# A change to a kernel

A Trainium2 kernel in raw Bass. Each change is traced through the code before it is run; then its result is given, and at the end why.

## The inputs

From the reference program:

~~~python
kernel_name = 'mk_adj_preln_d1_adj_r2_a1190a'
_drawn_inputs = setup_inputs
def setup_inputs(seed: int=0):
    np.random.seed(seed)
    _w = jnp.asarray
    def _rec_inputs():
        import jax
        import jax.numpy as jnp
        _gk = jax.random.key(seed)
        x = -0.0005207 + 1.001 * jax.random.normal(jax.random.fold_in(_gk, 1), (4096, 128), jnp.float32)
        _a = jax.random.bernoulli(jax.random.fold_in(_gk, 2), 0.00195312, (4096, 4096))
        _a = jnp.logical_or(_a, jnp.eye(4096, dtype=bool))
        _af = _a.astype(jnp.float32)
        _af = _af * jax.random.uniform(jax.random.fold_in(_gk, 3), (4096, 4096), jnp.float32, 0.05, 1)
        adj = _af
        return (x, adj)
    x, adj = _rec_inputs()
    def _L0_gnn_setup():
        import jax, jax.numpy as jnp
        import numpy as np
        D_IN = 128
        D_ATTN = 64
        STEPS = 2
        TOP_P = 0.9
        TAU = 1.0
        LN_EPS = 1e-05
        N_NODES = 4096
        def _top_p_attention(X, W1, W2, W3):
            q = X @ W1.T @ W2.T
            k = X @ W3.T
            logits = q @ k.T / TAU
            probs = jax.nn.softmax(logits, axis=-1)
            idx = jnp.argsort(-probs, axis=-1)
            sp = jnp.take_along_axis(probs, idx, axis=-1)
            cs = jnp.cumsum(sp, axis=-1)
            keep_sorted = cs - sp < TOP_P
            rows = jnp.arange(probs.shape[0])[:, None]
            mask = jnp.zeros(probs.shape, dtype=bool).at[rows, idx].set(keep_sorted)
            A = probs * mask
            return A / jnp.maximum(A.sum(-1, keepdims=True), 1e-12)
        key = jax.random.key(seed)
        ks = jax.random.split(key, 8)
        N, d, da, steps = (N_NODES, D_IN, D_ATTN, STEPS)
        X = jax.random.normal(ks[0], (N, d), dtype=jnp.float32)
        S = jax.random.uniform(ks[1], (N, N), dtype=jnp.float32)
        W1 = jax.random.normal(ks[2], (da, d), dtype=jnp.float32) / np.sqrt(d)
        W2 = jax.random.normal(ks[3], (da, da), dtype=jnp.float32) / np.sqrt(da)
        W3 = jax.random.normal(ks[4], (da, d), dtype=jnp.float32) / np.sqrt(d)
        U1 = jax.random.normal(ks[5], (steps, d, d), dtype=jnp.float32) / np.sqrt(d)
        U2 = jax.random.normal(ks[6], (steps, d, d), dtype=jnp.float32) / np.sqrt(d)
        ln_g = jnp.ones((d,), dtype=jnp.float32)
        ln_b = jnp.zeros((d,), dtype=jnp.float32)
        return {'X': X, 'S': S, 'W1': W1, 'W2': W2, 'W3': W3, 'U1': U1, 'U2': U2, 'ln_g': ln_g, 'ln_b': ln_b}
    _L0_gnn_all = _L0_gnn_setup()
    _L0_gnn_in = {k: v for k, v in _L0_gnn_all.items() if k in ('W1', 'W2', 'W3', 'U1', 'U2', 'ln_g', 'ln_b')}
    del _L0_gnn_all
    return {'x': x, 'adj': adj, 'L0_gnn_W1': _L0_gnn_in['W1'], 'L0_gnn_W2': _L0_gnn_in['W2'], 'L0_gnn_W3': _L0_gnn_in['W3'], 'L0_gnn_U1': _L0_gnn_in['U1'], 'L0_gnn_U2': _L0_gnn_in['U2'], 'L0_gnn_ln_g': _L0_gnn_in['ln_g'], 'L0_gnn_ln_b': _L0_gnn_in['ln_b']}
def setup_inputs(seed=0):
    import zlib
    import numpy as np
    out = dict(_drawn_inputs(seed))
    spreads = {'L0_gnn_ln_g': (1.0, 0.2), 'L0_gnn_ln_b': (0.0, 0.1)}
    factors = {}
    for name, (base, spread) in spreads.items():
        noise = np.random.default_rng([zlib.crc32(name.encode()), seed]).standard_normal(out[name].shape)
        drawn = base * np.exp(spread * noise) if base else spread * noise
        out[name] = jnp.asarray(drawn.astype(out[name].dtype))
    for name, factor in factors.items():
        out[name] = (out[name] * factor).astype(out[name].dtype)
    return out
~~~

## The kernel

This version passes the check below. Parts that the changes do not touch are left out, as marked.

~~~python
import math
from contextlib import ExitStack
import concourse.bass as bass
from concourse import mybir
F32 = mybir.dt.float32
BF16 = mybir.dt.bfloat16
I32 = mybir.dt.int32
U8 = mybir.dt.uint8
ALU = mybir.AluOpType
ACT = mybir.ActivationFunctionType
AX = mybir.AxisListType
P = 128
STEPS = 2
TOP_P = 0.9
LN_EPS = 1e-5
BANK = 512
BISECTIONS = 42
ROUND = 4e-6
GUESSES = (2, 3)
PASSES = (2, 3)
FIT = (((1036.006, 31.52957, 187.3382, 12.39108, -1976.677), (0.2168218, 2.57589, 0.1679492, -29.09772),
        (0.3511833, 0.5193884, -165.1593), (0.03148887, -11.18061), (936.4665,)),
# ... lines 23 to 28 stand in the diff
FEW = 30.0
LOWEST = -60.0
PIECES = 16
ROUNDS = 5
def program(nc, x, adj, adj_t, w1, w2_t, w3_t, u1_t, u2_t, ln_g, ln_b, eye, out):
    _, NT, D = x.shape
    N = NT * P
    DA = w1.shape[0]
    LN2 = math.log(2.0)
    LOG_SCALE, LOG_SHIFT = LN2 * 2.0 ** -23, (0.043 - 127) * LN2
    LOG_NODES = math.log(N / math.sqrt(2 * math.pi))
    PAIRS = NT // 2
    CHUNK = 2 * BANK
    BUFS = 4
    NC = N // CHUNK
    NB = N // BANK
    JC = 4
    AB = 4
# ... lines 47 to 50 left out
    xs_dram = nc.dram_tensor("x_shifted", [P, NT, D], F32, kind="Internal").ap()
    z_dram = nc.dram_tensor("z_sum", [P, NT, D], F32, kind="Internal").ap()
    def tiled(ap):
        return ap.rearrange("(t p) d -> p t d", p=P)
    with ExitStack() as ctx:
        def sb(name, shape, dt=F32):
            return ctx.enter_context(nc.sbuf_tensor(name, shape, dt))
        def sem(name):
            return ctx.enter_context(nc.semaphore(name))
        ps_logits = ctx.enter_context(nc.psum_tensor("ps_logits", [P, 2, CHUNK], F32))
        ps_turn = ctx.enter_context(nc.psum_tensor("ps_turn", [P, 2, BANK], F32))
        ps_att = ctx.enter_context(nc.psum_tensor("ps_att", [P, BANK], F32))
        ps_adj = ctx.enter_context(nc.psum_tensor("ps_adj", [P, BANK], F32))
        xa = sb("xa", [P, NT, D])
# ... lines 65 to 72 stand in the diff
        adj_out_t = sb("adj_out_t", [P, 2 * P])
        fin = sb("fin", [P, 2, 2, 2 * D])
        z_base = fin[:, 0, :, D:2 * D]
        z_pair = sb("z_pair", [P, 2, D])
        eye_sb = sb("eye_sb", [P, P])
        root = sb("root", [P, 1])
        wq2 = sb("wq2", [D, 2, DA])
        wk2 = sb("wk2", [D, 2, DA])
        u_eye = sb("u_eye", [D, 2, 2 * D])
        u_last = sb("u_last", [D, 2, D])
        row_inv = sb("row_inv", [P, NT])
        kept_inv = sb("kept_inv", [P, NT])
        kept = sb("kept", [P, NT])
        chunk_max = sb("chunk_max", [P, NC])
        neg_max = sb("neg_max", [P, BUFS])
        stat = sb("stat", [P, 6, NT])
        moment = sb("moment", [P, 3 * NT])
        model = sb("model", [P, 10, NT])
# ... lines 91 to 97 stand in the diff
        tests = sb("tests", [P, 12])
        flags = sb("flags", [P, 4])
        below = sb("below", [P, N])
        unused = sb("unused", [P, N], U8)
        q_spread = below[0:DA, 0:N // 2].bitcast(BF16)
        w1_sb = below[0:DA, 0:D]
        w2t_sb = below[0:DA, D:D + DA]
        MOST = NT - 2
        EARLY = NT - BUFS
# ... lines 107 to 116 stand in the diff
        window_sum = sb("window_sum", [P, 1 + 8 * ROUNDS])
        window_tmp = sb("window_tmp", [P, 8 * ROUNDS])
        bad = sb("bad", [P, 32])
        bad_t = sb("bad_t", [P, 32])
        bad_any = sb("bad_any", [P, 8])
        raw = sb("raw", [P, BUFS, 4])
        half_mass = sb("half_mass", [P, BUFS, 2])
        mass_of = sb("mass_of", [P, BUFS])
        expo = sb("expo", [P, BUFS, 4])
        point = sb("point", [P, BUFS, 4])
        top_of = sb("top_of", [P, BUFS])
        g = sb("g", [P, BUFS, 20])
        row_tmp = sb("row_tmp", [P, 2])
        row_sum = sb("row_sum", [P, NT])
        minus_one = sb("minus_one", [P, 1])
        minus_half = sb("minus_half", [P, 1])
# ... lines 133 to 142 stand in the diff
        centred = sem("centred")
        squared = sem("squared")
        var_ready = sem("var_ready")
        rooted = sem("rooted")
        normed = sem("normed")
        consts = sem("consts")
        wq_ready = sem("wq_ready")
        w_ready = sem("w_ready")
# ... lines 151 to 161 stand in the diff
        exp_ready = sem("exp_ready")
        masked = sem("masked")
        kept_ready = sem("kept_ready")
        gram_ready = sem("gram_ready")
        gram_copied = sem("gram_copied")
        half_ready = sem("half_ready")
        half_copied = sem("half_copied")
        key_gram_ready = sem("key_gram_ready")
        key_gram_copied = sem("key_gram_copied")
        key_sum_ready = sem("key_sum_ready")
        spread_ready = sem("spread_ready")
        spread_used = sem("spread_used")
        moments_ready = sem("moments_ready")
        moments_copied = sem("moments_copied")
# ... lines 176 to 212 left out
        norm_parts = ((z_early, EARLY, slice(0, EARLY)), (z_last[:], BUFS, slice(EARLY, NT)))
# ... lines 214 to 221 left out
        guess_count = {one: i + 1 for i, one in enumerate(guess_order)}
# ... lines 223 to 228 left out
        def _(sp):
            for g in range(NB):
                sp.dma_start(xa[:, bass.ts(g, G), :], x[:, bass.ts(g, G), :]).then_inc(loaded_x[g], 16)
            for b, u_t in enumerate((u2_t, u1_t)):
# ... lines 233 to 236 left out
            def load_adj(step, p, chunks):
                n = AC * (PAIRS * step + p)
                for c in chunks:
                    src = adj_t[p, :, bass.ts(c, JC), :]
# ... lines 241 to 243 left out
            def rows(ap, p):
                return ap[:, bass.ts(p, 2), :]
            def store(step, p):
                sp.wait_ge(z_ready, PAIRS * step + p + 1)
                sp.dma_start(rows(z_dram, p), z_pair[:]).then_inc(stored, 16)
                if step == 0:
                    sp.dma_start(rows(xa_dram, p), fin[:, 0, :, D:2 * D]).then_inc(stored, 16)
                    sp.dma_start(rows(xf_dram, p), fin[:, 1, :, D:2 * D]).then_inc(stored, 16)
            def load_base(p):
                if p > 0:
                    sp.wait_ge(z_ready, PAIRS + p)
                sp.dma_start(z_base, rows(z_dram, p)).then_inc(z_base_loaded, 16)
            def final_loads():
                sp.wait_ge(x_saved, 16)
                sp.wait_ge(logits_ready, STEPS * NT * NC)
                sp.dma_start(x_out, xs_dram).then_inc(x_out_loaded, 16)
                sp.dma_start(gain, ln_g.unsqueeze(0).to_broadcast([P, D])).then_inc(gain_loaded, 16)
            for step in range(STEPS):
# ... lines 262 to 276 left out
                if step == 0:
# ... lines 278 to 280 left out
                    sp.dma_start(xf[:, 0:MOST, :], xf_dram[:, 0:MOST, :]).then_inc(xf_most_loaded, 16)
                    sp.wait_ge(att_done, PAIRS)
                    sp.dma_start(xa[:, 0:MOST, :], xa_dram[:, 0:MOST, :]).then_inc(xa_most_loaded, 16)
                    store(0, PAIRS - 1)
                    sp.wait_ge(stored, stored_before(1, 0))
                    sp.dma_start(xa[:, MOST:NT, :], xa_dram[:, MOST:NT, :]).then_inc(xa_last_loaded, 16)
                    sp.dma_start(xf[:, MOST:NT, :], xf_dram[:, MOST:NT, :]).then_inc(xf_last_loaded, 16)
            sp.wait_ge(turn_full, fill_of_turn(1, NT - BUFS) + NB)
            sp.wait_ge(stored, stored_before(1, PAIRS - 2))
            sp.dma_start(z_early, z_dram[:, 0:EARLY, :]).then_inc(z_early_loaded, 16)
            for half, (_, _, tiles) in enumerate(norm_parts):
                sp.wait_ge(final_ready, half + 1)
                sp.dma_start(tiled(out)[:, tiles, :], x_out[:, tiles, :]).then_inc(out_stored, 16)
            sp.wait_ge(out_stored, 32)
        @block.tensor
        def _(pe):
            pe.wait_ge(loaded_w, 16 * 5)
            for half in range(2):
                mm = pe.matmul(ps_att[:, half * DA:(half + 1) * DA], w1_sb, w2t_sb, start=True, stop=True)
            mm.then_inc(wq_ready, 1)
            def build_qk(step):
                for g in range(NB):
                    n = NB * step + g
                    if step == 0:
                        pe.wait_ge(normed, g + 1)
                    if step == 0 and g == 0:
                        pe.wait_ge(w_ready, 1)
                    if step == 1 and g == 0:
                        pe.wait_ge(xa_most_loaded, 16)
                        pe.wait_ge(turn_free, FILLS)
                    if step == 1 and g == NB - 1:
# ... lines 312 to 318 stand in the diff
                        product(n - 1)
                mm.then_inc(gram_ready, 1)
                product(NB * step + NB - 1)
            def gram_of_keys(step):
                pe.wait_ge(gram_copied, step + 1)
                pe.matmul(ps_adj[:, 0:DA], gram[:], wk2[:, 0, :], start=True, stop=True).then_inc(half_ready, 1)
                pe.wait_ge(half_copied, step + 1)
                pe.matmul(ps_adj[0:DA, DA:2 * DA], wk2[:, 0, :], gram_half[:], start=True, stop=True)\
                    .then_inc(key_gram_ready, 1)
            def moments_of(step):
# ... lines 329 to 342 stand in the diff
                                   start=True, stop=True)
                mm.then_inc(moments_ready, 1)
            def turn_x(step, g):
                n = NB * step + g
                if n >= 2:
                    pe.wait_ge(xt_copied, n - 1)
                for j in range(BANK // P):
                    mm = pe.transpose(ps_turn[:, g % 2, j * P:(j + 1) * P], xa[:, 4 * g + j, :], eye_sb[:])
                mm.then_inc(xt_ready, 1)
# ... lines 352 to 358 stand in the diff
                mm.then_inc(qk_ready, 1)
            def logits_of(step, t, chunks=range(NC)):
                for c in chunks:
                    n = NC * NT * step + NC * t + c
# ... lines 363 to 372 stand in the diff
                pe.wait_ge(turn_free, fill_of_turn(step, t) + f + 1)
                for j in range(G * f, G * f + G):
                    mm = pe.matmul(ps_att[:, half], xa[:, j, :], probs_t[:, j, half], start=(j == 0), stop=(j == NT - 1))
                return mm
            def turn(step, t, behind=lambda f: None):
                base = fill_of_turn(step, t)
                buf = t % BUFS
                pe.wait_ge(masked, NT * step + t + 1)
                for f in range(NB):
                    if f >= 2:
                        behind(f - 2)
                    if base + f >= 2:
                        pe.wait_ge(turn_free, base + f - 1)
                    for j in range(BANK // P):
                        blk = BANK // P * f + j
                        mm = pe.transpose(ps_turn[:, f % 2, j * P:(j + 1) * P], bufs[:, buf, blk * P:(blk + 1) * P],
                                          eye_sb[:])
                    mm.then_inc(turn_full, 1)
            def att_product(step, p, tiles):
# ... lines 392 to 395 left out
                for j in tiles:
                    mm = pe.matmul(ps_att[:, 0:2 * P], xa[:, j, :], probs_t[:, j, :], start=(j == 0), stop=(j == NT - 1))
                if NT - 1 in tiles:
                    mm.then_inc(att_done, 1)
            def adj_product(step, p, chunks):
                n = PAIRS * step + p
                xf_in = xa if step == 0 else xf
                for c in chunks:
# ... lines 404 to 406 left out
                    for j in range(JC):
                        mm = pe.matmul(ps_adj[:, 0:2 * P], xf_in[:, JC * c + j, :], adj_buf[:, c % AB, j, :],
                                       start=(c == 0 and j == 0), stop=False, skip_group_check=True)
                    mm.then_inc(adj_used, 1)
                if AC - 1 not in chunks:
                    return
                for tile in range(2):
                    mm = pe.matmul(ps_adj[:, tile * P:(tile + 1) * P], xf_in[:, 2 * p + tile, :], eye_sb[:], start=False,
                                   stop=(tile == 1), skip_group_check=True)
                mm.then_inc(adj_done, 1)
            def finish(step, p):
                n = PAIRS * step + p
                base = fill_of_finish(step, p)
                width = 2 * D if step == 0 else D
                for b, (src, ready) in enumerate(((att_t, att_copied), (adj_out_t, adj_copied))):
                    pe.wait_ge(ready, n + 1)
                    pe.wait_ge(turn_free, base + b - 1)
                    for tile in range(2):
                        mm = pe.matmul(ps_turn[:, b, tile * 2 * D:tile * 2 * D + width], src[:, tile * P:(tile + 1) * P],
                                       (u_eye if step == 0 else u_last)[:, b, :], start=True, stop=True)
                    mm.then_inc(turn_full, 1)
            for step in range(STEPS):
# ... lines 429 to 436 stand in the diff
                if step == 0:
                    pe.wait_ge(loaded_u, 16 * 6)
                pe.wait_ge(moments_copied, step + 1)
                if step == 1:
                    pe.wait_ge(xf_most_loaded, 16)
                    pe.wait_ge(xf_last_loaded, 16)
                for t in range(NT - 1):
                    p, odd = t // 2, t % 2
                    ahead = t + 3 < NT
                    if t > 0:
                        turn(step, t - 1)
                    if ahead:
                        logits_of(step, t + 3, range(0, 2))
# ... lines 450 to 474 left out
        def _(act):
# ... lines 476 to 479 left out
            def sum_rows(t):
                act.wait_ge(rows_loaded, 16 * (t + 1))
                act.activation(adj_rows, adj_rows, ACT.Copy, accum_out=row_sum[:, t:t + 1]).then_inc(rows_summed, 1)
# ... lines 483 to 487 left out
            def square_x(g):
                act.wait_ge(centred, g + 1)
                act.activation(bufs[:, 0, bass.ts(g, BANK)], xa[:, bass.ts(g, G), :].rearrange("p t d -> p (t d)"),
                               ACT.Square).then_inc(squared, 1)
            def root_x(g):
                act.wait_ge(var_ready, g + 1)
                act.activation(stat[:, 3, bass.ts(g, G)], stat[:, 2, bass.ts(g, G)], ACT.Sqrt).then_inc(rooted, 1)
            def build_qk(step):
                start, end = NB * step, NB * (step + 1)
                if step == 0:
                    square_x(0)
                    square_x(1)
                    root_x(0)
                    square_x(2)
                    root_x(1)
                    act.wait_ge(wq_ready, 1)
                    act.activation(wq2[:].rearrange("p a b -> p (a b)"), ps_att[:, 0:2 * DA], ACT.Copy).then_inc(w_ready, 1)
                take_x(start)
                if step == 0:
                    square_x(3)
                    root_x(2)
                    load_rows(0)
                for n in range(start, end):
# ... lines 511 to 526 stand in the diff
                        root_x(g + 3)
            def take_x(n):
                act.wait_ge(xt_ready, n + 1)
                if n >= 2:
                    act.wait_ge(qk_ready, n - 1)
                act.activation(x_t[n % 2], ps_turn[:, n % 2, :], ACT.Copy).then_inc(xt_copied, 1)
            def copy_grams(step):
                act.wait_ge(gram_ready, step + 1)
                act.activation(gram[:], ps_att[:, 0:D], ACT.Copy).then_inc(gram_copied, 1)
                act.wait_ge(half_ready, step + 1)
                act.activation(gram_half[:], ps_adj[:, 0:DA], ACT.Copy).then_inc(half_copied, 1)
                act.wait_ge(key_gram_ready, step + 1)
                act.activation(key_gram[:], ps_adj[0:DA, DA:2 * DA], ACT.Copy).then_inc(key_gram_copied, 1)
            def exp_of(step, t):
                n, buf = NT * step + t, t % BUFS
                act.wait_ge(max_ready, n + 1)
                for half in range(2):
                    cols = slice(half * (N // 2), (half + 1) * (N // 2))
                    act.activation(bufs[:, buf, cols], bufs[:, buf, cols], ACT.Exp, bias=neg_max[:, buf:buf + 1],
                                   accum_out=half_mass[:, buf, half:half + 1]).then_inc(exp_ready, 1)
            def evaluate(step, t):
# ... lines 548 to 554 left out
                act.activation(unused[:], bufs[:, buf, :], ACT.Relu, scale=-1.0, bias=point[:, buf, 0:1],
                               accum_out=raw[:, buf, 0:1]).then_inc(eval_ready, 1)
# ... lines 557 to 559 left out
                act.activation(unused[:], bufs[:, buf, :], ACT.Sign, scale=-1.0, bias=point[:, buf, 0:1],
                               accum_out=raw[:, buf, 1:2]).then_inc(eval_ready, 1)
            def count_again(step, t):
# ... lines 563 to 565 left out
                act.activation(unused[:], bufs[:, buf, :], ACT.Sign, scale=-1.0, bias=point[:, buf, 3:4],
                               accum_out=raw[:, buf, 2:3]).then_inc(eval_ready, 1)
            def take_turned(step, t):
                base, par = fill_of_turn(step, t), t % 2
                for f in range(NB):
                    act.wait_ge(turn_full, base + f + 1)
                    act.activation(probs_t[:, 4 * f:4 * f + 4, par * P:(par + 1) * P],
                                   ps_turn[:, f % 2, :].rearrange("p (j i) -> p j i", i=P),
                                   ACT.Copy).then_inc(turn_free, 1)
            def copy_adj(step, p):
# ... lines 576 to 579 left out
                act.activation(adj_out_t[:], ps_adj[:, 0:2 * P], ACT.Copy).then_inc(adj_copied, 1)
            def copy_att(step, p):
                n = PAIRS * step + p
                act.wait_ge(att_done, n + 1)
                act.activation(att_t[:], ps_att[:, 0:2 * P], ACT.Copy).then_inc(att_copied, 1)
            def take_finished(step, p, b):
# ... lines 586 to 596 left out
                for tile in range(2):
                    last = act.activation(fin[:, b, tile, 0:width], ps_turn[:, b, tile * 2 * D:tile * 2 * D + width],
                                          ACT.Copy, scale=inv[:, bass.ds(2 * p + tile, 1)])
# ... lines 600 to 605 left out
            for step in range(STEPS):
# ... lines 607 to 609 left out
                act.activation(moment[:], ps_turn[:, 0, 0:3 * NT], ACT.Copy).then_inc(moments_copied, 1)
# ... lines 611 to 647 left out
        def _(pool):
            pool.memset(ones_half[:], 1.0).then_inc(consts, 1)
            pool.memset(root[:], ROOT).then_inc(consts, 1)
            pool.memset(minus_one[:], -1.0).then_inc(consts, 1)
            pool.memset(minus_half[:], -0.5).then_inc(consts, 1)
            pool.wait_ge(consts, 4)
            def add_z(step, p):
# ... lines 655 to 659 left out
                z = z_last[:, bass.ts(p - (PAIRS - 2), 2), :] if step == 1 and p >= PAIRS - 2 else z_pair[:]
                link(pool.tensor_tensor(z, fin[:, 0, :, 0:D], fin[:, 1, :, 0:D], ALU.add))
                if step == 0:
                    pool.tensor_tensor(z, z, xa[:, bass.ts(p, 2), :], ALU.add).then_inc(z_ready, 1)
# ... lines 664 to 667 left out
            def link(ins):
                links[0] += 1
                ins.then_inc(pool_seq, 1)
                pool.wait_ge(pool_seq, links[0])
            def beside(ins):
                links[0] += 1
                ins.then_inc(pool_seq, 1)
            def restart():
                pool.sem_clear(pool_seq)
                links[0] = 0
            mul, add, sub, low, high = ALU.mult, ALU.add, ALU.subtract, ALU.min, ALU.max
            mean, var, inv_sd, density_sd, base, c_0, c_a, c_u, tmp = (model[:, i, :] for i in range(9))
            def prepare(step):
                (k_00, k_0a, k_0r, k_0v, k_0u), (_, k_ar, k_av, _), (k_rr, k_rv, k_ru), (k_vv, k_vu), _ = FIT[step]
# ... lines 682 to 690 stand in the diff
                beside(pool.tensor_scalar(density_sd, inv_sd, math.sqrt(0.5), None, mul))
                link(pool.tensor_copy(base, inv_sd.bitcast(I32)))
                beside(pool.tensor_scalar(base, base, LOG_SCALE, LOG_SHIFT + LOG_NODES, mul, add))
                beside(pool.tensor_scalar(c_a, inv_sd, k_ar, k_0a, mul, add))
                beside(pool.tensor_scalar(c_u, inv_sd, k_ru, k_0u, mul, add))
                beside(pool.tensor_scalar(c_0, inv_sd, k_rr, k_0r, mul, add))
                link(pool.tensor_scalar(tmp, var, k_av, None, mul))
                link(pool.tensor_tensor(c_a, c_a, tmp, add))
                link(pool.tensor_scalar(tmp, var, k_vu, None, mul))
                link(pool.tensor_tensor(c_u, c_u, tmp, add))
                link(pool.tensor_tensor(c_0, c_0, inv_sd, mul))
                link(pool.tensor_scalar(tmp, inv_sd, k_rv, k_0v, mul, add))
                beside(pool.tensor_scalar(c_0, c_0, k_00, None, add))
                link(pool.tensor_tensor(tmp, tmp, var, mul))
                link(pool.tensor_tensor(c_0, c_0, tmp, add))
                link(pool.tensor_tensor(tmp, var, var, mul))
                link(pool.tensor_scalar(tmp, tmp, k_vv, None, mul))
                link(pool.tensor_tensor(c_0, c_0, tmp, add))
            def first_guess(step, t):
# ... lines 710 to 713 left out
                of = slice(t, t + 1)
# ... lines 715 to 717 left out
                link(pool.tensor_tensor(centre, mean[:, of], neg_max[:, par:par + 1], add))
# ... lines 719 to 735 left out
            def next_guess(step, t):
# ... lines 737 to 746 left out
                beside(pool.tensor_scalar(few, found, N - FEW, 2.0, ALU.is_gt, mul))
                link(pool.tensor_scalar(found, found, (AHEAD if step == 0 else 0.0) - N / 2.0, 8.0 * N, add, low))
# ... lines 749 to 772 left out
            def last_guess(step, t):
                par = t % BUFS
                tilt, few, gap, move, grown, half_back, gap_back, spacing, crossed, count = (
                    g[:, par, i:i + 1] for i in (5, 9, 10, 11, 12, 15, 14, 16, 18, 19))
                second = point[:, par, 3:4]
                restart()
                pool.wait_ge(eval_ready, passes(step, t) + 3)
                link(pool.tensor_scalar(crossed, raw[:, par, 2:3], -1.0, raw[:, par, 1:2], mul, add))
                beside(pool.tensor_scalar(gap, crossed, half_back, gap_back, mul, add))
                link(pool.tensor_scalar(count, crossed, -1.0, crossed, mul, high))
                link(pool.tensor_scalar(count, count, SHRINK, None, add))
                beside(pool.tensor_scalar(move, gap, AHEAD, spacing, add, mul))
                link(pool.tensor_tensor(count, count, minus_one[:], ALU.pow))
                link(pool.tensor_scalar(move, move, count, 1.0, mul, low))
                link(pool.tensor_scalar(move, move, -0.8, None, high))
                link(pool.tensor_scalar(grown, move, tilt, 1.0, mul, add))
# ... lines 789 to 804 stand in the diff
                first_guess(step, 1)
                if step == 1:
                    last_guess(step, 0)
                    next_guess(step, 1)
                for t in range(NT):
                    p, odd = t // 2, t % 2
                    if step == 0 and t + 1 < NT:
                        next_guess(step, t + 1)
                    if not odd and p > 1:
                        add_z(step, p - 2)
                    if t + 2 < NT:
                        first_guess(step, t + 2)
                    if step == 1 and t + 1 < NT:
                        last_guess(step, t + 1)
# ... lines 819 to 824 left out
        def _(dve):
            chain = [0]
            def link(ins):
                chain[0] += 1
                ins.then_inc(dve_seq, 1)
                dve.wait_ge(dve_seq, chain[0])
# ... lines 831 to 836 left out
            def over_rows_of(g, row):
                return stat[:, row, bass.ts(g, G)].unsqueeze(2).to_broadcast([P, G, D])
            def centre_x(g):
                x_g, of = xa[:, bass.ts(g, G), :], bass.ts(g, G)
                dve.wait_ge(loaded_x[g], 16)
                link(dve.tensor_reduce(stat[:, 0, of], x_g, AX.X, ALU.add))
                link(dve.tensor_scalar(stat[:, 1, of], stat[:, 0, of], 1.0 / D, None, ALU.mult))
                dve.tensor_tensor(x_g, x_g, over_rows_of(g, 1), ALU.subtract).then_inc(centred, 1)
            def variance_of(g):
                of = bass.ts(g, G)
                dve.wait_ge(squared, g + 1)
                link(dve.tensor_reduce(stat[:, 0, of], bufs[:, 0, bass.ts(g, BANK)].rearrange("p (t d) -> p t d", d=D),
                                       AX.X, ALU.add))
                dve.tensor_scalar(stat[:, 2, of], stat[:, 0, of], 1.0 / D, LN_EPS, ALU.mult, ALU.add).then_inc(var_ready, 1)
            def norm_x(g):
                x_g, of = xa[:, bass.ts(g, G), :], bass.ts(g, G)
                dve.wait_ge(rooted, g + 1)
                link(dve.reciprocal(stat[:, 4, of], stat[:, 3, of]))
                dve.scalar_tensor_tensor(out=x_g, in0=x_g, scalar=0.0, in1=over_rows_of(g, 4), op0=ALU.max, op1=ALU.mult)\
                    .then_inc(normed, 1)
            def build_qk(step):
                if step == 0:
                    centre_x(0)
                    centre_x(1)
                    variance_of(0)
                    centre_x(2)
                    norm_x(0)
                    variance_of(1)
                    centre_x(3)
                    norm_x(1)
# ... lines 867 to 903 stand in the diff
                dve.wait_ge(logits_ready, NC * n + c + 1)
                if c == 0 and n >= BUFS:
                    last = n - BUFS
                    dve.wait_ge(turn_full, fill_of_turn(last // NT, last % NT) + NB)
                if c == 0 and n == BUFS - 1:
                    dve.wait_ge(x_saved, 16)
                if c == 0 and n > 0:
                    dve.wait_ge(max_ready, n)
                dve.tensor_scalar(bufs[:, buf, c * CHUNK:(c + 1) * CHUNK], ps_logits[:, c % 2, :], 1.0, None,
                                  ALU.mult, ALU.max, accum_out=chunk_max[:, c:c + 1]).then_inc(logits_taken, 1)
            def maximum(step, t):
                n, buf = NT * step + t, t % BUFS
                dve.wait_ge(logits_taken, NC * n + NC)
                dve.tensor_reduce(neg_max[:, buf:buf + 1], chunk_max[:], AX.X, ALU.max, negate=True)\
                    .then_inc(max_ready, 1)
            assert NC == 4
            mul, add, sub, is_lt, is_le, is_ge, is_gt = (ALU.mult, ALU.add, ALU.subtract, ALU.is_lt, ALU.is_le,
# ... lines 921 to 926 left out
            def all_bad(other=lambda: None):
                link(dve.transpose(bad_t[:], bad[:]))
                link(dve.tensor_reduce(bad_any[:, 0:1], bad_t[:], AX.X, ALU.max))
# ... lines 930 to 934 left out
                dve.tensor_reduce(bad_any[0:1, 5:6], bad_any[0:1, 0:4], AX.X, ALU.max).then_inc(dve_seq, 1)
# ... lines 936 to 938 left out
            def window_cut(e, par, between=lambda: None):
                total, top = mass_of[:, par:par + 1], top_of[:, par:par + 1]
                link(dve.scalar_tensor_tensor(out=below[:], in0=e, scalar=top, in1=e, op0=is_le, op1=mul, accum_out=tail))
                link(dve.tensor_scalar(lack, total, TOP_P - 1.0, tail, mul, add))
                width = N // PIECES
# ... lines 944 to 947 left out
                dve.tensor_scalar(least, total, -ROUND, lack, mul, add).then_inc(dve_seq, 1)
                dve.tensor_scalar(most, total, ROUND, lack, mul, add).then_inc(dve_seq, 1)
# ... lines 950 to 952 left out
                dve.tensor_reduce(eighth, small[:].rearrange("p (i k) -> p i k", k=8)[:, :, 7], AX.X, ALU.max)\
# ... lines 954 to 962 left out
                link(dve.tensor_reduce(cut_test, window_tmp[:], AX.X, ALU.min))
                link(dve.scalar_tensor_tensor(out=window_tmp[:], in0=window[:], scalar=cut_test, in1=window[:], op0=is_ge,
                                              op1=mul, accum_out=mass_test))
                link(dve.tensor_scalar(short, mass_test, cut_test, None, sub))
                link(dve.scalar_tensor_tensor(out=flags[:], in0=left, scalar=none, in1=right, op0=add, op1=is_ge,
                                              accum_out=bad[:, 0:1]))
            def window_failed():
                link(dve.tensor_reduce(bad[:, 0:1], flags[:, 0:3], AX.X, ALU.max))
                link(dve.tensor_scalar(cut, cut_test, 1.0, None, mul))
                link(dve.scalar_tensor_tensor(out=window_tmp[:], in0=window[:], scalar=cut, in1=window[:], op0=is_gt,
                                              op1=mul, accum_out=over))
# ... lines 974 to 993 left out
            def general_cut(e, par):
# ... lines 995 to 997 left out
                with dve.Fori(0, BISECTIONS) as _i:
                    restart()
                    link(dve.tensor_scalar(mid, low, high, 0.5, add, mul))
                    link(dve.scalar_tensor_tensor(out=below[:], in0=e, scalar=mid, in1=e, op0=is_gt, op1=mul,
                                                  accum_out=mass))
# ... lines 1003 to 1010 left out
                link(dve.scalar_tensor_tensor(out=below[:], in0=e, scalar=cut, in1=e, op0=is_gt, op1=mul, accum_out=over))
# ... lines 1012 to 1019 left out
            def search(step, t):
# ... lines 1021 to 1060 left out
                dve.scalar_tensor_tensor(out=e, in0=e, scalar=cut_test, in1=e, op0=is_ge, op1=mul,
                                         accum_out=kept[:, t:t + 1]).then_inc(masked, 1)
                if t % 2:
                    pair = slice(t - 1, t + 1)
# ... lines 1065 to 1067 left out
            def invert_rows(p):
                dve.wait_ge(rows_summed, 2 * p + 2)
                link(dve.tensor_scalar(row_tmp[:], row_sum[:, bass.ts(p, 2)], 1.0, None, ALU.add))
                dve.reciprocal(row_inv[:, bass.ts(p, 2)], row_tmp[:]).then_inc(row_inv_ready, 1)
# ... lines 1072 to 1088 left out
            for half, (z, n, tiles) in enumerate(norm_parts):
# ... lines 1090 to 1097 left out
                link(dve.tensor_reduce(stat[:, 0, tiles], z, AX.X, ALU.add))
                link(dve.tensor_scalar(stat[:, 1, tiles], stat[:, 0, tiles], 1.0 / D, None, ALU.mult))
                link(dve.tensor_tensor(z, z, over_rows(stat[:, 1, tiles]), ALU.subtract))
                link(dve.tensor_tensor(squares[:, tiles, :], z, z, ALU.mult))
                link(dve.tensor_reduce(stat[:, 0, tiles], squares[:, tiles, :], AX.X, ALU.add))
                dve.tensor_scalar(stat[:, 2, tiles], stat[:, 0, tiles], 1.0 / D, LN_EPS, ALU.mult, ALU.add)\
                    .then_inc(final_var, 1)
                link(dve.tensor_tensor(z, z, gain.unsqueeze(1).to_broadcast([P, n, D]), ALU.mult))
                dve.wait_ge(final_root, half + 1)
                link(dve.reciprocal(stat[:, 4, tiles], stat[:, 3, tiles]))
                link(dve.tensor_tensor(z, z, over_rows(stat[:, 4, tiles]), ALU.mult))
                dve.tensor_tensor(x_out[:, tiles, :], x_out[:, tiles, :], z, ALU.add).then_inc(final_ready, 1)
# ... lines 1110 to 1133 left out
~~~

## The check

Each version is built for the chip and then run in the instruction-level simulator with its race detector on. The run must end, and the outputs must be finite and agree with the reference within bounds. A version can fail by a data race, a semaphore race, a deadlock, NaN or inf, wrong values, a read of memory that it has not written, or a refusal by the build. The simulator fills memory that was never written with NaN and refuses most reads of bytes that still belong to an earlier tile. The race detector takes semaphore waits and drains, with what follows from them, as order. Queue order serves between TensorE's matmuls and transposes, except in the row-tile case below; on another engine it does not order a compute instruction's write after an earlier compute instruction's read, whatever the distance. It also counts as data races, when nothing orders them, two engines on one PSUM bank and 32-partition quadrant, reads included; two matmuls from different row tiles of one tiling mode into one bank and quadrant; and two Pool instructions in which different Q7 cores both read or both write the same 16 partitions, the cores being counted from each operand's start partition. A wait on an engine's compute instruction covers its earlier compute instructions. Most reads of SBUF or PSUM bytes last written under another tensor's name are refused, padding included.

## Change 1, to the kernel above

~~~diff
--- before.py
+++ after.py
@@ -23,6 +23,7 @@
        ((3064.828, 84.69452, 56.84225, 20.79385, -5429.973), (0.5793702, 1.001703, 0.2991108, -74.41246),
         (0.3296734, -3.690579, -51.25389), (-0.006668411, -16.91651), (2407.304,)))
 ROOT = 1.0 / 64
+CUT_ONCE = 1.0028
 AHEAD = 13.0
 AHEAD_AGAIN = 14.0
 SHRINK = 80.0
@@ -65,8 +66,9 @@
         xf = sb("xf", [P, NT, D])
         bufs = sb("bufs", [P, BUFS, N])
         probs_t = sb("probs_t", [P, NT, 2 * P])
-        qk = sb("qk", [P, 5, N], BF16)
-        q_ab, q_ac, k_ab, k_ba, k_ca = (qk[:, i, :] for i in range(5))
+        q_sb = sb("q_sb", [P, N])
+        k_sb = sb("k_sb", [P, N // 2])
+        q_top, xa_top = (ap.bitcast(BF16)[:, 1::2] for ap in (q_sb[:], xa[:].rearrange("p t d -> p (t d)")))
         warm = sb("warm", [P, 1])
         adj_buf = sb("adj_buf", [P, AB, JC, 2 * P])
         att_t = sb("att_t", [P, 2 * P])
@@ -91,7 +93,7 @@
         gram = sb("gram", [P, D])
         gram_half = sb("gram_half", [P, DA])
         key_gram = sb("key_gram", [DA, DA], BF16)
-        key_parts = sb("key_parts", [P, NB + 1])
+        key_parts = sb("key_parts", [P, NB // 2 + 1])
         key_sum = sb("key_sum", [P, 2], BF16)
         ones_half = sb("ones_half", [P, 1], BF16)
         s = sb("s", [P, 12])
@@ -107,10 +109,10 @@
         z_early = bufs[:, 0, 0:EARLY * D].rearrange("p (t d) -> p t d", d=D)
         z_last = bufs[:, 2, 0:BUFS * D].rearrange("p (t d) -> p t d", d=D)
         x_shifted = bufs[:, 3, :].rearrange("p (t d) -> p t d", d=D)
-        x_out = qk[:, 1:3, :].rearrange("p a n -> p (a n)").bitcast(F32).rearrange("p (t d) -> p t d", d=D)
+        x_out = q_sb[:].rearrange("p (t d) -> p t d", d=D)
         adj_rows = xf[:].rearrange("p t d -> p (t d)")
         squares = bufs[:, 1, :].rearrange("p (t d) -> p t d", d=D)
-        gain = q_ab[:, 0:2 * D].bitcast(F32)
+        gain = k_sb[:, 0:D]
         shift = z_pair[:, 0, :]
         small = sb("small", [P, 8 * PIECES])
         window = sb("window", [P, 8 * ROUNDS])
@@ -133,10 +135,10 @@
         def build_tile(tile, tiles=2):
             return probs_t[:, tile:tile + tiles, :].rearrange("p a b -> p (a b)")
         x_t = [build_tile(2 * i) for i in range(2)]
-        rest = [[build_tile(4 + 4 * i + 2 * w) for w in range(2)] for i in range(2)]
         G = BANK // P
-        lo, hi = slice(0, DA), slice(DA, 2 * DA)
-        first = (q_ac, k_ca)
+        halves = (slice(0, DA), slice(DA, 2 * DA))
+        def keys_of(g):
+            return k_sb[halves[g % 2], bass.ts(g // 2, BANK)], key_parts[halves[g % 2], g // 2:g // 2 + 1]
         loaded_x = [sem(f"loaded_x{g}") for g in range(NB)]
         loaded_w = sem("loaded_w")
         loaded_u = sem("loaded_u")
@@ -151,11 +153,8 @@
         xt_ready = sem("xt_ready")
         xt_copied = sem("xt_copied")
         qk_ready = sem("qk_ready")
-        part1_ready = sem("part1_ready")
-        part1_sub = sem("part1_sub")
-        part2_ready = sem("part2_ready")
-        part3_ready = sem("part3_ready")
-        placed = sem("placed")
+        q_copied = sem("q_copied")
+        k_copied = sem("k_copied")
         logits_ready = sem("logits_ready")
         logits_taken = sem("logits_taken")
         max_ready = sem("max_ready")
@@ -312,7 +311,7 @@
                         pe.wait_ge(xa_last_loaded, 16)
                     turn_x(step, g)
                     for j in range(G):
-                        rows = xa[:, G * g + j, :]
+                        rows = xa_top[:, bass.ts(G * g + j, D)]
                         mm = pe.matmul(ps_att[:, 0:D], rows, rows, start=(g == 0 and j == 0),
                                        stop=(g == NB - 1 and j == G - 1))
                     if g > 0:
@@ -329,14 +328,14 @@
                 pe.wait_ge(key_gram_copied, step + 1)
                 for g in range(NB):
                     n = NB * step + g
-                    pe.wait_ge(placed, n + 1)
+                    pe.wait_ge(q_copied, n + 1)
                     if g >= 2:
                         pe.wait_ge(spread_used, n - 1)
-                    pe.matmul((ps_att, ps_adj)[g % 2][0:DA, :], key_gram[:], q_ab[0:DA, g * BANK:(g + 1) * BANK],
+                    pe.matmul((ps_att, ps_adj)[g % 2][0:DA, :], key_gram[:], q_top[0:DA, g * BANK:(g + 1) * BANK],
                               start=True, stop=True).then_inc(spread_ready, 1)
                 pe.wait_ge(key_sum_ready, step + 1)
                 for t in range(NT):
-                    pe.matmul(ps_turn[:, 0, 2 * t:2 * t + 2], q_ab[:, bass.ts(t, P)], key_sum[:], start=True, stop=True)
+                    pe.matmul(ps_turn[:, 0, 2 * t:2 * t + 2], q_top[:, bass.ts(t, P)], key_sum[:], start=True, stop=True)
                 pe.wait_ge(spread_used, NB * (step + 1))
                 for t in range(NT):
                     mm = pe.matmul(ps_turn[:, 0, 2 * NT + t:2 * NT + t + 1], q_spread[:, bass.ts(t, P)], ones_half[0:DA, :],
@@ -352,7 +351,8 @@
             def product(n):
                 pe.wait_ge(xt_copied, n + 1)
                 if n >= 2:
-                    pe.wait_ge(part1_sub, 2 * (n - 1))
+                    pe.wait_ge(q_copied, n - 1)
+                    pe.wait_ge(k_copied, n - 1)
                 for w, weight in enumerate((wq2, wk2)):
                     mm = pe.matmul(ps_logits[:, n % 2, w * BANK:(w + 1) * BANK], weight[:].rearrange("p a b -> p (a b)"),
                                    x_t[n % 2], start=True, stop=True)
@@ -363,10 +363,8 @@
                     if n >= 2:
                         pe.wait_ge(logits_taken, n - 1)
                     for b in range(2):
-                        dst = ps_logits[:, c % 2, b * BANK:(b + 1) * BANK]
-                        cols = slice((2 * c + b) * BANK, (2 * c + b + 1) * BANK)
-                        for m, (q, k) in enumerate(((q_ab, k_ab), (q_ab, k_ba), (q_ac, k_ca))):
-                            mm = pe.matmul(dst, q[:, bass.ts(t, P)], k[:, cols], start=(m == 0), stop=(m == 2))
+                        mm = pe.matmul(ps_logits[:, c % 2, b * BANK:(b + 1) * BANK], q_sb[halves[b], bass.ts(t, P)],
+                                       k_sb[halves[b], bass.ts(c, BANK)], start=True, stop=True)
                     mm.then_inc(logits_ready, 1)
             def att_of_fill(step, t, f):
                 half = slice(t % 2 * P, t % 2 * P + P)
@@ -429,8 +427,7 @@
                 build_qk(step)
                 gram_of_keys(step)
                 moments_of(step)
-                pe.wait_ge(part2_ready, 3 * NB * (step + 1))
-                pe.wait_ge(part3_ready, 2 * NB * (step + 1))
+                pe.wait_ge(k_copied, NB * (step + 1))
                 for t in range(2):
                     logits_of(step, t)
                 logits_of(step, 2)
@@ -511,16 +508,13 @@
                     g, i = n - start, n % 2
                     cols = bass.ts(g, BANK)
                     act.wait_ge(qk_ready, n + 1)
-                    for w in range(2):
-                        act.activation(first[w][:, cols], ps_logits[:, i, w * BANK:(w + 1) * BANK], ACT.Copy,
-                                       accum_out=key_parts[:, g:g + 1] if w else None).then_inc(part1_ready, 1)
+                    act.activation(q_sb[:, cols], ps_logits[:, i, 0:BANK], ACT.Copy).then_inc(q_copied, 1)
                     if n + 1 < end:
                         take_x(n + 1)
-                    act.wait_ge(part1_sub, 2 * n + 1)
-                    act.activation(q_ab[hi, cols], rest[i][0][hi, :], ACT.Copy).then_inc(part2_ready, 1)
-                    act.wait_ge(part1_sub, 2 * n + 2)
-                    act.activation(k_ab[hi, cols], rest[i][1][hi, :], ACT.Copy).then_inc(part2_ready, 1)
-                    act.activation(k_ba[lo, cols], rest[i][1][lo, :], ACT.Copy).then_inc(part2_ready, 1)
+                    if step == 0:
+                        keys, part = keys_of(g)
+                        act.activation(keys, ps_logits[halves[g % 2], i, BANK:2 * BANK], ACT.Copy, accum_out=part)\
+                            .then_inc(k_copied, 1)
                     if step == 0 and g + 4 < NB:
                         square_x(g + 4)
                     if step == 0 and g + 3 < NB:
@@ -682,9 +676,9 @@
                 restart()
                 pool.wait_ge(moments_copied, step + 1)
                 link(pool.tensor_tensor(mean, moment[:, 0:2 * NT:2], moment[:, 1:2 * NT:2], add))
-                link(pool.tensor_scalar(mean, mean, 1.0 / N, None, mul))
+                link(pool.tensor_scalar(mean, mean, CUT_ONCE / N, None, mul))
                 link(pool.tensor_tensor(tmp, mean, mean, mul))
-                link(pool.tensor_scalar(var, moment[:, 2 * NT:3 * NT], 1.0 / N, None, mul))
+                link(pool.tensor_scalar(var, moment[:, 2 * NT:3 * NT], CUT_ONCE ** 3 / N, None, mul))
                 link(pool.tensor_tensor(var, var, tmp, sub))
                 link(pool.tensor_scalar(var, var, 1e-6, None, high))
                 link(pool.tensor_tensor(inv_sd, var, minus_half[:].to_broadcast([P, NT]), ALU.pow))
@@ -789,16 +783,7 @@
                 link(pool.tensor_scalar(grown, grown, move, 1.0, mul, add))
                 link(pool.tensor_scalar(top_of[:, par:par + 1], grown, second, few, mul, high))
                 pool.sem_inc(guess_ready, 1)
-            def place_parts(step):
-                for g in range(NB):
-                    n = NB * step + g
-                    cols = bass.ts(g, BANK)
-                    pool.wait_ge(part1_ready, 2 * n + 1)
-                    pool.tensor_copy(q_ab[lo, cols], q_ac[lo, cols])
-                    pool.wait_ge(part1_ready, 2 * n + 2)
-                    pool.tensor_copy(k_ba[hi, cols], k_ca[hi, cols]).then_inc(placed, 1)
             for step in range(STEPS):
-                place_parts(step)
                 prepare(step)
                 first_guess(step, 0)
                 next_guess(step, 0)
@@ -867,37 +852,29 @@
                     variance_of(2)
                 for g in range(NB):
                     n = NB * step + g
-                    i = n % 2
-                    cols = bass.ts(g, BANK)
-                    for w in range(2):
-                        dve.wait_ge(part1_ready, 2 * n + w + 1)
-                        if w == 1:
-                            dve.tensor_copy(k_ab[lo, cols], k_ca[lo, cols])
-                        dve.tensor_tensor(rest[i][w], ps_logits[:, i, w * BANK:(w + 1) * BANK], first[w][:, cols],
-                                          ALU.subtract).then_inc(part1_sub, 1)
+                    if step == 1:
+                        keys, part = keys_of(g)
+                        dve.wait_ge(qk_ready, n + 1)
+                        dve.tensor_scalar(keys, ps_logits[halves[g % 2], n % 2, BANK:2 * BANK], 1.0, None, ALU.mult, ALU.add,
+                                          accum_out=part).then_inc(k_copied, 1)
                     if step == 0 and g + 4 < NB:
                         centre_x(g + 4)
                     if step == 0 and g + 3 < NB:
                         variance_of(g + 3)
                     if step == 0 and g + 2 < NB:
                         norm_x(g + 2)
-                    dve.wait_ge(part2_ready, 3 * n + 1)
-                    dve.tensor_tensor(q_ac[hi, cols], rest[i][0][hi, :], q_ab[hi, cols], ALU.subtract)\
-                        .then_inc(part3_ready, 1)
-                    dve.wait_ge(part2_ready, 3 * n + 3)
-                    dve.tensor_tensor(k_ca[lo, cols], rest[i][1][lo, :], k_ba[lo, cols], ALU.subtract)\
-                        .then_inc(part3_ready, 1)
-                dve.wait_ge(part1_ready, 2 * NB * (step + 1))
-                link(dve.tensor_reduce(key_parts[:, NB:NB + 1], key_parts[:, 0:NB], AX.X, ALU.add))
-                link(dve.tensor_copy(key_sum[:, 0:1], key_parts[:, NB:NB + 1]))
-                dve.tensor_tensor(key_sum[:, 1:2], key_parts[:, NB:NB + 1], key_sum[:, 0:1], ALU.subtract)\
+                total = key_parts[:, NB // 2:NB // 2 + 1]
+                dve.wait_ge(k_copied, NB * (step + 1))
+                link(dve.tensor_reduce(total, key_parts[:, 0:NB // 2], AX.X, ALU.add))
+                link(dve.tensor_copy(key_sum[:, 0:1], total))
+                dve.tensor_tensor(key_sum[:, 1:2], total, key_sum[:, 0:1], ALU.subtract)\
                     .then_inc(key_sum_ready, 1)
             def spread_moments(step):
                 for g in range(NB):
                     n = NB * step + g
                     cols = slice(g * BANK, (g + 1) * BANK)
                     dve.wait_ge(spread_ready, n + 1)
-                    dve.tensor_tensor(q_spread[:, cols], (ps_att, ps_adj)[g % 2][0:DA, :], q_ab[0:DA, cols], ALU.mult)\
+                    dve.tensor_tensor(q_spread[:, cols], (ps_att, ps_adj)[g % 2][0:DA, :], q_sb[0:DA, cols], ALU.mult)\
                         .then_inc(spread_used, 1)
             def take(step, t, c):
                 n, buf = NT * step + t, t % BUFS
~~~

### Trace

1. The hunks in order.
   - `CUT_ONCE = 1.0028` is added.
   - `qk` (5×4096 bf16, 40960 bytes per partition) becomes `q_sb` (16384) and `k_sb` (8192), with bf16 views `q_top` and `xa_top`.
   - `key_parts` goes from 9 columns to 5.
   - `x_out` and `gain` move to `q_sb` and `k_sb`.
   - `rest` and `first` go; `halves` and `keys_of` arrive.
   - Semaphores `part1_*`, `part2_ready`, `part3_ready` and `placed` go; `q_copied` and `k_copied` come.
   - The gram reads `xa_top`. Moments read `q_top` and wait on `q_copied`. `product` gets new waits.
   - Each logits bank gets one K=64 fp32 matmul in place of three bf16 ones.
   - ACT copies q always, and k in step 0. DVE copies k in step 1.
   - Pool scales mean and variance by `CUT_ONCE` and loses `place_parts`. `spread_moments` reads `q_sb`.

2. Layout. The weights hold two copies of DA=64 columns, so product output has q twice over 128 partitions, and k likewise. `keys_of(0)` is partitions 0-63, columns 0-511; `keys_of(1)` is partitions 64-127, same columns; `keys_of(7)` is the upper half, columns 1536-2047. Logits chunk c, bank b reads `k_sb[halves[b], bass.ts(c, BANK)]`, which is group 2c+b. For c=3, b=1 that is group 7. The destination columns (2c+b)·512 agree. Both operands start on the same partition, 0 or 64, which is legal. The contraction is one full q·k.

3. Do the two row tiles meet in one PSUM bank? `ps_logits` spans four banks. Tile 0 writes only the b=0 banks and tile 64 only the b=1 banks, in both chunk parities. Earlier writers are full-array products, ordered by `q_copied` in moments and `k_copied, NB * (step + 1)`. The increment sits on the b=1 matmul; the Trainium skill's TensorE page says matmuls complete in program order, so it covers b=0 as well.

4. Are the bf16 views right? `[:, 1::2]` of the bitcast takes the high half of each little-endian fp32 word, which is a truncated bf16 at 2-byte alignment. Both matmul operands are bf16 wherever the views are used: `rows, rows`, `key_gram` and `key_sum`. PSUM output stays fp32. The mean truncation loss is about 2^-8/1.4 = 0.0028. The mean uses it once. The variance has two gram factors and one `q_top`, hence the cube. These values only steer guesses. The mask itself comes from fp32 logits.

5. Key sums. Columns 0-3 of `key_parts` are written on the lower half by even g and on the upper half by odd g, so all 128 partitions are filled before `dve.wait_ge(k_copied, NB * (step + 1))`. The K=128 matmul with duplicated q adds the two halves, giving the total. Column 4 is written by the reduce before it is read. No unwritten byte is read.

6. Product buffers. `product(2)` writes half 0 of `ps_logits` after `q_copied` >= 1 and `k_copied` >= 1, meaning group 0 is copied. `product(7)` needs 6 of each, covering group 5. `product(8)` follows the step-1 waits `xa_most_loaded` and `turn_free, FILLS`, so step-0 logits are consumed. In step 1 ACT reads bank (i,0) while DVE reads bank (i,1), and PE writes the other i. These are different banks.

7. Can increments of `k_copied` mix? Values 1-8 are ACT's. DVE has waited for 8 before leaving step 0, and its first own copy also waits `qk_ready` 9. Values 9-16 are DVE's alone. `product(9)` waits for 8 and `product(10)` for 9, so each wait has one meaning.

8. Deadlock in step 0? ACT n=0 needs `qk_ready` 1; PE reaches it after `turn_x(1)`, which needs `normed` 2, given by `norm_x(1)` before the DVE loop. `take_x(1)` needs `xt_ready` 2, already issued. ACT then copies k and runs `square_x(4)` on `centred` 5, which DVE provides at g=0 without waiting on a copy. `norm_x(2)` needs `rooted` 3, given before ACT's loop. In the middle, n=3 needs `normed` 5, from `norm_x(4)` at DVE g=2, which needs `root_x(4)` at ACT n=1. At n=7 PE has made its last product. No cycle appears.

9. Overwrites in step 1. `q_sb` and `k_sb` writers wait on `qk_ready` n+1, an increment later than every step-0 logits matmul. DVE's own reads of `q_sb` were reported by `spread_used`, which PE awaited. `key_parts` was last read by linked DVE instructions. `x_out` and `gain` are DMA targets only after `logits_ready, STEPS * NT * NC`. `x_out` is 32×128 = 4096 fp32, exactly `q_sb`, and `gain` fits `k_sb`.

10. What did `placed` order besides its copies? Pool does `pool.memset(ones_half[:], 1.0)`, then `pool.wait_ge(consts, 4)`, then formerly `placed`. PE reads `ones_half[0:DA, :]` in `moments_of`. Its remaining waits there are `key_gram_copied`, `q_copied`, `spread_used` and `key_sum_ready`, which come from ACT and DVE. PE itself has no wait on `consts`. The order must now come through ACT or DVE having seen Pool first. ACT's opening lines 476 to 479 and DVE's 831 to 836 are left out. `warm`, a [P, 1] tensor, has no printed use, and an ACT preheat from a Pool constant would supply the path through `q_copied`. The printed lines neither show this nor exclude it, so the point stays open.

11. Other waits lost with `place_parts`. `prepare` starts with `restart()`, and earlier uses of `pool_seq` end in `link` in the printed code. It then waits on `moments_copied` before touching `model`. All its operands start at partition 0, so the Q7 cores split alike.

12. Operand legality. ACT and DVE read PSUM partitions 64-127 and write the same SBUF partitions. `tensor_scalar` with `ALU.add` and `accum_out` has the form of `take`. The `spread_moments` instruction has one PSUM and one SBUF input. SBUF use falls by about 16 KiB.

13. Weighing. Layout, counts, banks, values and space close. The riskiest access is PE's read of `ones_half`; if no unseen ACT or DVE line waits on `consts`, it would be a data race in step 0. No printed line establishes a failure, so a pass is the forecast, with that race as the main alternative. Of the new accesses, the riskiest that closes is the row-tiled logits write into `ps_logits`, closed by the `q_copied` waits in `moments_of`, `pe.wait_ge(k_copied, NB * (step + 1))` and the fixed bank per tile.

Verdict before the run: it passes the check (chance of passing: 64 in 100).

### Result

The version failed with a data race.

~~~text
RaceCondition: Single-core race (core 0)
READ(ones_half) without proper synchronization with prior op WRITE(ones_half) which is Pool instruction #5, but this READ is only synchronized with Pool instructions through #4.
Prior Instruction I-10102 :  PL Memset out=[dt.bfloat16@ones_half_set:[[1, 128], [1, 1]]] mode=Const constant=16256  update:S[consts]++1
Current Instruction I-902 :  PE Matmult wait:S[spread_used]>=8 out=[dt.float32@ps_turn_set+64:[[1024, 128], [1, 1]]] in=[dt.bfloat16@ones_half_set:[[1, 64], [1, 1]], dt.bfloat16@below_set:[[8192, 64], [1, 128]]] start_tensor_calc=True stop_tensor_calc=True tile_size=(64, 128) tile_position=(0, 0) 
~~~

## Trying a fix

Step 10 found this: PE's I-902 reads `ones_half[0:DA, :]`, written by Pool #5, while PE is covered only through #4. Deleting `pe.wait_ge(placed, n + 1)` set it off. `moments_of` needs its own `consts` >= 4, covering all four memsets; bringing `place_parts` back would undo the change.

~~~diff
--- before.py
+++ after.py
@@ -337,4 +337,5 @@
                 for t in range(NT):
                     pe.matmul(ps_turn[:, 0, 2 * t:2 * t + 2], q_top[:, bass.ts(t, P)], key_sum[:], start=True, stop=True)
+                pe.wait_ge(consts, 4)
                 pe.wait_ge(spread_used, NB * (step + 1))
                 for t in range(NT):
~~~

Pool makes four increments of `consts` before it waits on anything in its printed block, so PE's wait has one meaning, is met early and adds no cycle; in step 1 it is already true. No space changes. The main risk is a second lost order through `placed`, or a value fault, later in the run. The printed buffers shared with Pool keep `moments_copied`, `eval_ready`, `guess_ready` or `z_ready`, so a pass is likely. Chance of passing: 83 in 100.

The patched version passed the check.

The run confirms that the missing order was the fault and that no second one lay behind it; the patched version was not run on a chip. It cures the race at the read, and nothing of the change is given up. No other printed read needs the same mend. That `consts` has one meaning, and that `guess_ready` still orders the buffers shared with Pool, rests partly on left-out lines, a guess which the pass agrees with.

## Why change 1 failed

In the kernel before the change, `placed` was incremented by Pool copies issued after `pool.wait_ge(consts, 4)`, so it carried the memset of `ones_half` to PE. Its replacement, `q_copied`, comes from ACT. The deciding rule, that only waits and what follows from them order two engines, is in the check's description; the Trainium skill's architecture page likewise says that engines synchronise only through semaphores.

On a chip the order is equally absent. Pool issues the memset first and the read comes only after the whole step-0 build, so whether stale bytes would ever be read is not settled; not run.

The trace in hindsight. Step 10 found the exact pair and the removed `placed` path, then left it open: "an ACT preheat from a Pool constant would supply the path". That link was conjecture, built on `warm` having no printed use. Step 13 then turned "No printed line establishes a failure" into a forecast of a pass.

The printed code pointed the other way. The only printed wait on `consts` was Pool's own. The printed ACT and DVE waits in the step-0 build are on PE, ACT, DVE or load semaphores. After `place_parts` went, Pool's next printed work, `prepare`, waits on `moments_copied`, and that comes after PE's read, so no later Pool increment could help. A removed cross-engine wait with no printed replacement should have ranked as the likely first failure.

The counts of steps 6 and 12 stand on a recount: `product(7)` needs 6 copies, and the tensors shrink by 40960 - 24576 = 16384 bytes. One reason in step 9 is false: the last read of `key_parts` is not linked. The subtraction into `key_sum[:, 1:2]` reads column 4 and carries only `.then_inc(key_sum_ready, 1)`. The step-1 overwrite is still ordered, because PE waits on `key_sum_ready` in `moments_of` before it issues the step-1 products whose `qk_ready` DVE awaits.

To carry over. When a change deletes an engine's producer block and the waits on it, list every earlier read or write of that engine, constants included, that those waits ordered before a conflicting access on another engine, and find for each such access a remaining chain of waits back to it. If no printed chain exists, a supposed one should not carry the forecast.
